# Node input loads and output stores moved from the SP queue to the Activation queue, with a shifted steady-state loop range

A Trainium2 kernel in raw Bass, reviewed for correctness before it was run.

## The reference

~~~python
import numpy as np
import jax
import jax.numpy as jnp
def _softmax(x, axis=-1):
    return jax.nn.softmax(x, axis=axis)
def _gelu(x):
    return jax.nn.gelu(x, approximate=True)
def _silu(x):
    return jax.nn.silu(x)
def _sigmoid(x):
    return jax.nn.sigmoid(x)
def _layernorm(x, axis=-1, eps=1e-05):
    m = jnp.mean(x, axis=axis, keepdims=True)
    v = jnp.var(x, axis=axis, keepdims=True)
    return (x - m) / jnp.sqrt(v + eps)
def _scatter_add(tgt, idx, src, axis=0):
    return tgt.at[idx].add(src)
def _segment_sum(src, seg, n):
    return jax.ops.segment_sum(src, seg, n)
kernel_name = 'mk_gnn_preln_d1_gnn_r32_b36566'
def setup_inputs(seed: int=0):
    np.random.seed(seed)
    _w = jnp.asarray
    def _rec_inputs():
        import jax
        import jax.numpy as jnp
        _gk = jax.random.key(seed)
        x = -0.000202 + 1 * jax.random.normal(jax.random.fold_in(_gk, 1), (50000, 128), jnp.float32)
        src = jax.random.randint(jax.random.fold_in(_gk, 2), (25000,), 0, 50000, jnp.int32)
        dst = jax.random.randint(jax.random.fold_in(_gk, 3), (25000,), 0, 50000, jnp.int32)
        _o = jnp.argsort(dst, stable=True)
        src = src[_o]
        dst = dst[_o]
        edge_attr_32 = 0.000279952 + 1.00013 * jax.random.normal(jax.random.fold_in(_gk, 11), (25000, 32), jnp.float32)
        node_vec = jax.random.uniform(jax.random.fold_in(_gk, 13), (50000,), jnp.float32, 0.0, 0.999884)
        return (x, src, dst, edge_attr_32, node_vec)
    x, src, dst, edge_attr_32, node_vec = _rec_inputs()
    def _L0_gnn_setup():
        import jax, jax.numpy as jnp
        import numpy as np
        N_NODES = 50000
        N_EDGES = 20000
        HIDDEN = 128
        EDGE_DIM = 32
        def _init_linear(key, fan_in, fan_out):
            kw, kb = jax.random.split(key)
            bound = 1.0 / np.sqrt(fan_in)
            W = jax.random.uniform(kw, (fan_in, fan_out), jnp.float32, -bound, bound)
            b = jax.random.uniform(kb, (fan_out,), jnp.float32, -bound, bound)
            return (W, b)
        def _layernorm(x, gamma, beta, eps=1e-05):
            mu = jnp.mean(x, axis=-1, keepdims=True)
            var = jnp.mean(jnp.square(x - mu), axis=-1, keepdims=True)
            return (x - mu) * jax.lax.rsqrt(var + eps) * gamma + beta
        key = jax.random.key(seed)
        ks = jax.random.split(key, 10)
        node_features = jax.random.normal(ks[0], (N_NODES, HIDDEN), jnp.float32)
        edge_index = jax.random.randint(ks[1], (2, N_EDGES), 0, N_NODES, jnp.int64)
        edge_features = jax.random.normal(ks[2], (N_EDGES, EDGE_DIM), jnp.float32)
        coordination = jax.random.uniform(ks[3], (N_NODES,), jnp.float32)
        msg_in = 2 * HIDDEN + EDGE_DIM + 2
        upd_in = 2 * HIDDEN + 1
        mW1, mb1 = _init_linear(ks[4], msg_in, HIDDEN)
        mW2, mb2 = _init_linear(ks[5], HIDDEN, HIDDEN)
        uW1, ub1 = _init_linear(ks[6], upd_in, HIDDEN)
        uW2, ub2 = _init_linear(ks[7], HIDDEN, HIDDEN)
        ln_gamma = jnp.ones((HIDDEN,), jnp.float32)
        ln_beta = jnp.zeros((HIDDEN,), jnp.float32)
        return {'node_features': node_features, 'edge_index': edge_index, 'edge_features': edge_features, 'coordination': coordination, 'mW1': mW1, 'mb1': mb1, 'mW2': mW2, 'mb2': mb2, 'uW1': uW1, 'ub1': ub1, 'uW2': uW2, 'ub2': ub2, 'ln_gamma': ln_gamma, 'ln_beta': ln_beta}
    _L0_gnn_all = _L0_gnn_setup()
    _L0_gnn_in = {k: v for k, v in _L0_gnn_all.items() if k in ('mW1', 'mb1', 'mW2', 'mb2', 'uW1', 'ub1', 'uW2', 'ub2', 'ln_gamma', 'ln_beta')}
    del _L0_gnn_all
    return {'x': x, 'src': src, 'dst': dst, 'edge_attr_32': edge_attr_32, 'node_vec': node_vec, 'L0_gnn_mW1': _L0_gnn_in['mW1'], 'L0_gnn_mb1': _L0_gnn_in['mb1'], 'L0_gnn_mW2': _L0_gnn_in['mW2'], 'L0_gnn_mb2': _L0_gnn_in['mb2'], 'L0_gnn_uW1': _L0_gnn_in['uW1'], 'L0_gnn_ub1': _L0_gnn_in['ub1'], 'L0_gnn_uW2': _L0_gnn_in['uW2'], 'L0_gnn_ub2': _L0_gnn_in['ub2'], 'L0_gnn_ln_gamma': _L0_gnn_in['ln_gamma'], 'L0_gnn_ln_beta': _L0_gnn_in['ln_beta']}
def reference(x, src, dst, edge_attr_32, node_vec, L0_gnn_mW1, L0_gnn_mb1, L0_gnn_mW2, L0_gnn_mb2, L0_gnn_uW1, L0_gnn_ub1, L0_gnn_uW2, L0_gnn_ub2, L0_gnn_ln_gamma, L0_gnn_ln_beta):
    import jax
    import jax.numpy as jnp
    def _L0_gnn_ref(node_features, edge_index, edge_features, coordination, mW1, mb1, mW2, mb2, uW1, ub1, uW2, ub2, ln_gamma, ln_beta):
        import jax, jax.numpy as jnp
        import numpy as np
        N_NODES = 50000
        N_EDGES = 20000
        HIDDEN = 128
        EDGE_DIM = 32
        def _init_linear(key, fan_in, fan_out):
            kw, kb = jax.random.split(key)
            bound = 1.0 / np.sqrt(fan_in)
            W = jax.random.uniform(kw, (fan_in, fan_out), jnp.float32, -bound, bound)
            b = jax.random.uniform(kb, (fan_out,), jnp.float32, -bound, bound)
            return (W, b)
        def _layernorm(x, gamma, beta, eps=1e-05):
            mu = jnp.mean(x, axis=-1, keepdims=True)
            var = jnp.mean(jnp.square(x - mu), axis=-1, keepdims=True)
            return (x - mu) * jax.lax.rsqrt(var + eps) * gamma + beta
        n_nodes = node_features.shape[0]
        src, dst = (edge_index[0], edge_index[1])
        edge_input = jnp.concatenate([node_features[src], node_features[dst], edge_features, coordination[src][:, None], coordination[dst][:, None]], axis=-1)
        h = jax.nn.silu(edge_input @ mW1 + mb1)
        messages = h @ mW2 + mb2
        aggregated = jax.ops.segment_sum(messages, dst, num_segments=n_nodes)
        update_input = jnp.concatenate([node_features, aggregated, coordination[:, None]], axis=-1)
        u = jax.nn.silu(update_input @ uW1 + ub1)
        upd = u @ uW2 + ub2
        return _layernorm(node_features + upd, ln_gamma, ln_beta)
    edge_index = jnp.stack([src, dst])
    h = jnp.maximum(_layernorm(x, axis=-1), 0.0)
    x = x + _L0_gnn_ref(h, edge_index, edge_attr_32, node_vec, L0_gnn_mW1, L0_gnn_mb1, L0_gnn_mW2, L0_gnn_mb2, L0_gnn_uW1, L0_gnn_ub1, L0_gnn_uW2, L0_gnn_ub2, L0_gnn_ln_gamma, L0_gnn_ln_beta)
    return x
_drawn_inputs = setup_inputs
def setup_inputs(seed=0):
    import zlib
    import numpy as np
    out = dict(_drawn_inputs(seed))
    spreads = {'L0_gnn_ln_gamma': (1.0, 0.2), 'L0_gnn_ln_beta': (0.0, 0.1)}
    factors = {'edge_attr_32': 8.0,
     'node_vec': 8.0,
     'L0_gnn_mW1': 5.093,
     'L0_gnn_mb1': 34.836,
     'L0_gnn_mW2': 4.941,
     'L0_gnn_mb2': 51.506,
     'L0_gnn_ub1': 6.929}
    for name, (base, spread) in spreads.items():
        noise = np.random.default_rng([zlib.crc32(name.encode()), seed]).standard_normal(out[name].shape)
        drawn = base * np.exp(spread * noise) if base else spread * noise
        out[name] = jnp.asarray(drawn.astype(out[name].dtype))
    for name, factor in factors.items():
        out[name] = (out[name] * factor).astype(out[name].dtype)
    return out
~~~

## The kernel before

This version passed the check below.

Parts that the change does not touch are left out, as marked.

~~~python
from contextlib import ExitStack
import concourse.bass as bass
from concourse import mybir
P = 128
H = 128
EDGE_DIM = 32
NODES = 50000
EDGES = 25000
EPS = 1e-5
E_TILES = 4
E_STEP = E_TILES * P
EDGE_STEPS = -(-EDGES // E_STEP)
EDGES_PAD = EDGE_STEPS * E_STEP
EDGE_PAIRS = -(-EDGE_STEPS // 2)
EDGE_COLS = EDGES_PAD // P
N_TILES = 8
N_STEP = N_TILES * P
NODE_STEPS = -(-NODES // N_STEP)
NODES_PAD = NODE_STEPS * N_STEP
NODE_BLOCKS = NODE_STEPS * N_TILES
ROW = H + 1
FEAT = EDGE_DIM + 2
COORDS = 2 * E_TILES
MSG_ROW = H + 1
WINDOW = 112
SEARCH = 256
PER_LANE = 4
LANES = NODE_BLOCKS // PER_LANE
LANE_EDGES = PER_LANE * E_STEP // N_TILES
SEEN = LANE_EDGES + 2 * SEARCH
MSG_ROWS = EDGES_PAD + P
NO_NODE = NODES_PAD + N_STEP
TABLE_STEPS = -(-(NO_NODE + 1 + P) // N_STEP)
TABLE_ROWS = TABLE_STEPS * N_STEP
DUMMY = TABLE_ROWS - P
POOL_TILES = 6
RING = 4
NODE_LAG = 4
BEFORE_FLAG = 1
MAGIC = 0x5F3759DF
ROOT_SCALE, ROOT_A, ROOT_B = 0.7233932484367724, (-3.0692141, 2.756387), (-0.65370209, 0.8934843)
C_IDENT, C_LOWER = 0, P
C_BOUND = 2 * P
C_SEARCH = C_BOUND + PER_LANE + 1
C_BASE = C_SEARCH + PER_LANE + 1
C_DUMMY = C_BASE + NODE_BLOCKS
C_COLS = C_DUMMY + 1
WHOLE, EDGES_ONLY, NODES_ONLY = "whole", "edges", "nodes"
def wait(eng, semaphore, count):
    if isinstance(count, int) and count <= 0:
        return
    eng.wait_ge(semaphore, count)
def wait_apart(eng, semaphore, count, passed):
    if isinstance(count, int) and count <= 0:
        return
    eng.wait_ge(semaphore, count)
# ... lines 57 to 66 left out
class Iteration:
    def __init__(self, mode, phase, quarter):
# ... lines 69 to 71 left out
        self.edges, self.nodes = mode != NODES_ONLY, mode != EDGES_ONLY
        self.lag = NODE_LAG if mode == WHOLE else RING
    def _step(self, shift, steps, present):
        n = self.n + shift
        if not present or (isinstance(n, int) and not 0 <= n < steps):
            return None
        return Step(n, self.phase + shift, self.quarter)
    def edge(self, shift):
        return self._step(shift, EDGE_STEPS, self.edges)
    def node(self, shift):
        return self._step(shift - self.lag, NODE_STEPS, self.nodes)
    def edges_upto(self, shift):
        if not self.edges:
            return EDGE_STEPS
        n = self.n + shift + 1
        return min(max(n, 0), EDGE_STEPS) if isinstance(n, int) else n
    def nodes_upto(self, shift):
        if not self.nodes:
            return 0
        n = self.n - self.lag + shift + 1
        return min(max(n, 0), NODE_STEPS) if isinstance(n, int) else n
    def begins_nodes(self):
        return isinstance(self.n, int) and self.n == (BEFORE_FLAG if self.mode == WHOLE else 0)
    def stats_before(self):
        return self.n + (EDGE_STEPS - 1 if self.mode == NODES_ONLY else 0)
PIPELINES = {WHOLE: (9, 45, NODE_STEPS + NODE_LAG + 2),
             EDGES_ONLY: (8, 44, EDGE_STEPS + 3),
             NODES_ONLY: (8, 48, NODE_STEPS + RING + 2)}
def run_pipeline(eng, mode, body, begin=0):
    first, last, total = PIPELINES[mode]
    for n in range(begin, first):
        body(Iteration(mode, n % RING, n // RING))
    with eng.Fori(first // RING, last // RING) as quarter:
        for phase in range(first % RING, first % RING + RING):
            body(Iteration(mode, phase, quarter))
    for n in range(last, total):
        body(Iteration(mode, n % RING, n // RING))
def gnn_layer(nc, rows, x_steps, ends, dst_all, dst_seen, attr, node_vec, mW1, mb1, mW2, mb2, uW1, ub1, uW2, ub2,
              gamma, beta, consts, iota_row, out):
    f32, bf16, i32 = mybir.dt.float32, mybir.dt.bfloat16, mybir.dt.int32
    ALU, ACT, AX = mybir.AluOpType, mybir.ActivationFunctionType, mybir.AxisListType
    ends_v = ends.rearrange("(s p) c -> s p c", p=P)
    attr_v = attr.rearrange("(s f) c -> s f c", f=EDGE_DIM)
    x_v = x_steps.rearrange("(s p) (j f) -> s p j f", p=P, j=N_TILES)
    out_v = out.rearrange("(s p) (j f) -> s p j f", p=P, j=N_TILES)
    coord_v = node_vec.rearrange("(s o j p) -> s o j p", o=1, j=N_TILES, p=P)
    msgs = nc.dram_tensor("msgs", (MSG_ROWS, MSG_ROW), f32, kind="Internal").ap()
    msgs_v = msgs[0:EDGES_PAD, :].rearrange("(s p t) f -> s p t f", p=P, t=E_TILES)
    first_dram = nc.dram_tensor("first_dram", (LANES, PER_LANE), i32, kind="Internal").ap()
    table = nc.dram_tensor("table", (TABLE_ROWS, H), f32, kind="Internal").ap()
# ... lines 122 to 124 left out
    with ctx:
        def sb(name, shape, dt=f32):
            return ctx.enter_context(nc.sbuf_tensor(name, shape, dt))
        def pb(name, shape, dt=f32):
            return ctx.enter_context(nc.psum_tensor(name, shape, dt))
        def sem(name):
            return ctx.enter_context(nc.semaphore(name))
# ... lines 132 to 161 left out
        msg = [sb(f"msg{b}", [P, E_TILES, MSG_ROW]) for b in range(RING)]
        x_in = [sb(f"x_in{b}", [P, N_TILES, H]) for b in range(RING)]
        x_beta = [sb(f"x_beta{b}", [P, N_TILES, H]) for b in range(RING)]
        x_norm = [sb(f"x_norm{b}", [P, N_TILES, H]) for b in range(2)]
# ... lines 166 to 170 left out
        centred = sb("centred", [P, N_TILES, H])
        y_out = [sb(f"y_out{b}", [P, N_TILES, H]) for b in range(2)]
        NS = 3 * N_TILES
        stats = sb("stats", [P, NS, 6])
# ... lines 175 to 205 left out
        msg_stored = [sem(f"msg_stored{b}") for b in range(RING)]
        x_loaded = [sem(f"x_loaded{b}") for b in range(RING)]
        coord_loaded = [sem(f"coord_loaded{b}") for b in range(2)]
        msg_loaded = [[sem(f"msg_loaded{b}{h}") for h in range(2)] for b in range(2)]
        stored = [sem(f"stored{b}") for b in range(2)]
        dst_copied, ends_norm_ready = sem("dst_copied"), sem("ends_norm_ready")
        ends_transposed, ends_copied = sem("ends_transposed"), sem("ends_copied")
        hidden_e_summed, hidden_e_ready = sem("hidden_e_summed"), sem("hidden_e_ready")
        msg_summed, msg_ready = sem("msg_summed"), sem("msg_ready")
        x_beta_low_ready, x_beta_high_ready, x_norm_ready = sem("x_beta_low_ready"), sem("x_beta_high_ready"), sem("x_norm_ready")
        x_transposed, x_copied = sem("x_transposed"), sem("x_copied")
        match_ready, iota_loaded = sem("match_ready"), sem("iota_loaded")
        hidden_n_summed, hidden_n_ready = sem("hidden_n_summed"), sem("hidden_n_ready")
        update_summed, centred_ready, out_ready = sem("update_summed"), sem("centred_ready"), sem("out_ready")
        y_mean_ready, half_out = sem("y_mean_ready"), sem("half_out")
        ends_stats, x_stats, y_stats = sem("ends_stats"), sem("x_stats"), sem("y_stats")
        stat_ops, rstd_ready = sem("stat_ops"), sem("rstd_ready")
# ... lines 223 to 231 left out
        N_FOLD, N_WEIGHTS, N_LATE = 6, 5, 2
        def run_steps(eng, body, scatter=None, after_first=None):
# ... lines 234 to 238 left out
            with eng.If(flag > 0):
                run_pipeline(eng, WHOLE, body, BEFORE_FLAG)
            with eng.Else():
                run_pipeline(eng, EDGES_ONLY, body, BEFORE_FLAG)
# ... lines 243 to 246 left out
        def _(sp):
            def load_edges(s):
                b = s.slot
                for past in (b, b + 1):
                    wait_apart(sp, gathered[past], s.fills4 * 32 * E_TILES, sp_passed)
                wait_apart(sp, dst_copied, s.n - RING + 2, sp_passed)
                sp.dma_start(end_idx[b // 2][:, :, :, :].rearrange("p s t c -> p (s t c)"), ends_v[s.pair()]).then_inc(edge_loaded[b // 2], 16)
            def load_attr(s):
                b = s.slot
                wait_apart(sp, hidden_e_summed, s.n - RING + 2, sp_passed)
                sp.dma_start(feat_t[b // 2][0:EDGE_DIM, :, :].rearrange("f s e -> f (s e)"), attr_v[s.pair()]).then_inc(attr_loaded[b // 2], 16)
            def move_coords(s):
                b = s.slot
                wait_apart(sp, coords_copied, s.n + 1, sp_passed)
                wait_apart(sp, hidden_e_summed, s.n - RING + 1, sp_passed)
                for side in range(2):
                    sp.dma_start(feat_t[b // 2][EDGE_DIM + side:EDGE_DIM + side + 1, b % 2, :].rearrange("o (t p) -> o t p", p=P),
                                 coords[b][side * E_TILES:(side + 1) * E_TILES, :]).then_inc(coords_moved[b], 16)
            def load_nodes(k):
                b = k.slot
                wait_apart(sp, x_norm_ready, k.n - RING + 1, sp_passed)
                wait_apart(sp, x_beta_low_ready, k.n - RING + 1, sp_passed)
                wait_apart(sp, x_beta_high_ready, k.n - RING + 1, sp_passed)
                sp.dma_start(x_in[b][:, :, :], x_v[k.n]).then_inc(x_loaded[b], 16)
            def store_nodes(k):
                wait_apart(sp, out_ready, k.n + 1, sp_passed)
                if isinstance(k.n, int) and k.n == NODE_STEPS - 1:
                    tail = slice(N_TILES // 2, N_TILES)
                    sp.dma_start(out_v[k.n][:, tail, :], y_out[k.half][:, tail, :]).then_inc(stored[k.half], 16)
                else:
                    sp.dma_start(out_v[k.n], y_out[k.half][:, :, :]).then_inc(stored[k.half], 16)
            def body(it):
                soon, k, done, e, own = it.node(1), it.node(0), it.node(-2), it.edge(-2), it.edge(-1)
                def load_ahead():
                    if further := it.node(5):
                        if it.begins_nodes():
                            for n in range(further.n):
                                load_nodes(Step(n, n, 0))
                        load_nodes(further)
                def load_pairs():
                    if (s := it.edge(2)) and s.slot % 2 == 0:
                        load_edges(s)
                    if (s := it.edge(0)) and s.slot % 2 == 0:
                        load_attr(s)
                def store_messages():
                    if not e:
                        return
                    wait_apart(sp, dst_copied, e.n + 1, sp_passed)
                    wait_apart(sp, msg_ready, e.n + 1, sp_passed)
                    sp.dma_start(msgs_v[e.n], msg[e.slot][:, :, :]).then_inc(msg_stored[e.slot], 16)
                def load_row():
                    if not soon:
                        return
                    wait_apart(sp, hidden_n_summed, 2 * soon.n - 2, sp_passed)
                    sp.dma_start(match[soon.half][WINDOW:WINDOW + 1, :, :], coord_v[soon.n]).then_inc(coord_loaded[soon.half], 16)
                def find_windows():
                    if not soon or it.mode != WHOLE:
                        return None
                    if isinstance(soon.n, int) and soon.n == 0:
                        sp.wait_ge(first_loaded, 16)
                        sp.wait_ge(tail_cleared, 16)
                        sp.wait_ge(msg_stored[0], 16)
                    return [sp.value_load(first_edge[0:1, bass.ds(N_TILES * soon.n + j, 1)]) for j in range(N_TILES)]
                def load_windows(firsts):
                    if not soon:
                        return
                    if it.mode == WHOLE:
                        if past := it.edge(2 - NODE_LAG):
                            wait_apart(sp, msg_stored[past.slot], 16 * (past.fills4 + 1), sp_passed)
                        for j in range(N_TILES):
                            sp.dma_start(msg_in[soon.half][0:WINDOW, j, :], msgs[bass.ds(firsts[j], WINDOW), :]).then_inc(
                                msg_loaded[soon.half][2 * j // N_TILES], 16)
                        return
                    if isinstance(soon.n, int) and soon.n == 0:
                        sp.wait_ge(lone_scattered, 16 * EDGE_COLS)
                    sp.dma_start(agg_in[soon.half][:, :, :], table_v[soon.n]).then_inc(agg_loaded[soon.half], 16)
                if not k:
                    load_ahead()
                    if own:
                        move_coords(own)
                    load_pairs()
                    firsts = find_windows()
                    store_messages()
                    load_row()
                    load_windows(firsts)
                else:
                    if own:
                        move_coords(own)
                    store_messages()
                    load_row()
                    load_windows(find_windows())
                    load_ahead()
                    load_pairs()
                if done:
                    if isinstance(done.n, int) and done.n == NODE_STEPS - 1:
                        sp.wait_ge(half_out, 1)
                        sp.dma_start(out_v[done.n][:, 0:N_TILES // 2, :], y_out[done.half][:, 0:N_TILES // 2, :]).then_inc(stored[done.half], 16)
                    store_nodes(done)
            def scatter():
                sp.wait_ge(first_loaded, 16)
                sp.wait_ge(tail_cleared, 16)
                for b in range(RING):
                    sp.wait_ge(msg_stored[b], 16 * len(range(b, EDGE_STEPS, RING)))
                with sp.Fori(0, TABLE_STEPS) as s:
                    sp.dma_start(table_clear[s], zeros[:, :, :]).then_inc(table_cleared, 16)
                with sp.Fori(0, EDGE_COLS) as i:
                    sp.wait_ge(lone_scattered, 16 * i)
                    sp.dma_start(lone_msg[:, :], msgs[bass.ds(P * i, P), :]).then_inc(lone_loaded, 16)
                    sp.dma_start(lone_own[:, :], dst_all.rearrange("(i p o) -> i p o", p=P, o=1)[i]).then_inc(lone_loaded, 16)
                    sp.dma_start(lone_dst[:, :], dst_all.rearrange("(i p) -> i p", p=P)[bass.ds(i, 1), :].broadcast_to([P, P])).then_inc(lone_loaded, 16)
            load_edges(Step(0, 0, 0))
            sp.dma_start(seen[:, :], dst_seen).then_inc(seen_loaded, 16)
            sp.dma_start(const[:, :], consts).then_inc(consts_loaded, 16)
            sp.wait_ge(zeros_made, 1)
            sp.dma_start(msgs[EDGES_PAD:MSG_ROWS, :], zeros[:, 0:2, :].rearrange("p a b -> p (a b)")[:, 0:MSG_ROW]).then_inc(tail_cleared, 16)
            sp.wait_ge(first_ready, 1)
            sp.dma_start(first_dram, first_i[:, :]).then_inc(first_stored, 16)
            sp.wait_ge(first_stored, 16)
            sp.dma_start(first_edge[:, :], first_dram.rearrange("(o a) b -> o (a b)", o=1)).then_inc(first_loaded, 16)
            run_steps(sp, body, scatter)
            for b in range(2):
                sp.wait_ge(stored[b], 16 * ((NODE_STEPS + 1 - b) // 2 + (b == (NODE_STEPS - 1) % 2)))
        @block.gpsimd
        def _(pool):
# ... lines 371 to 376 left out
            def body(it):
                new, later = it.edge(0), it.node(2)
                if new:
                    wait_apart(pool, edge_loaded[new.slot // 2], (new.fills4 + 1) * 16, pool_passed)
                    wait_apart(pool, ends_norm_ready, new.n - RING + 1, pool_passed)
                    wait_apart(pool, coords_turned, new.n - RING + 1, pool_passed)
                    for t in range(E_TILES):
                        gather(new, t, 0, ends_in[new.slot][:, 0, t, :])
                        gather(new, t, 1, ends_in[new.slot][:, 1, t, :])
                if later and it.node(0):
                    pool.wait_ge(x_loaded[later.slot], 16 * (later.fills4 + 1))
                    if isinstance(later.n, int) and later.n == 2:
                        pool.wait_ge(late_loaded, 16 * N_LATE)
                    wait(pool, out_ready, later.n - RING + 1)
                    if isinstance(later.n, int) and later.n == 2:
                        pool.wait_ge(x_beta_low_ready, 2)
                    else:
                        wait(pool, match_ready, 2 * later.n - 2)
                    nc.gpsimd.tensor_tensor(x_beta[later.slot][:, 0:POOL_TILES, :], x_in[later.slot][:, 0:POOL_TILES, :],
                                            beta_row[:, :, :].broadcast_to([P, POOL_TILES, H]), ALU.add).then_inc(x_beta_low_ready, 1)
            def scatter():
                pool.wait_ge(table_cleared, 16 * TABLE_STEPS)
# ... lines 399 to 412 left out
        def _(pe):
            def cols(t):
                return slice(t * P, (t + 1) * P)
            pe.wait_ge(consts_loaded, 16)
            pe.wait_ge(worst_ready, 1)
# ... lines 418 to 429 left out
            def body(it):
                near, k, own, e = it.node(1), it.node(0), it.edge(-1), it.edge(-2)
                def begin_messages():
                    if not e:
# ... lines 434 to 447 left out
                def turn_nodes(edges_copied):
                    if not near:
                        return
                    pe.wait_ge(x_norm_ready, near.n + 1)
                    wait(pe, x_copied, near.n)
                    wait(pe, ends_copied, edges_copied)
# ... lines 454 to 485 left out
                pe.wait_ge(coord_loaded[k.half], 16 * (k.fills2 + 1))
                if isinstance(k.n, int) and k.n == 0:
                    pe.wait_ge(coord_rows_loaded, 32)
                if it.mode == NODES_ONLY:
                    pe.wait_ge(agg_loaded[k.half], 16 * (k.fills2 + 1))
                for half in range(2):
                    tiles = range(half * E_TILES, (half + 1) * E_TILES)
                    bank = slice(half * E_STEP, (half + 1) * E_STEP)
                    wait(pe, hidden_n_ready, 2 * k.n - 1 + half)
                    nc.tensor.matmul(ps_hid[:, bank], w_node[:, :], h_t[k.half][:, bank], start=True, stop=False)
                    pe.wait_ge(match_ready, 2 * k.n + 1 + half)
                    for j in tiles:
                        last = nc.tensor.matmul(ps_hid[:, cols(j)], msg_in[k.half][0:WINDOW + 1, j, 0:H], match[k.half][0:WINDOW + 1, j, :],
                                                start=False, stop=j == tiles[-1] and it.mode == WHOLE)
                        if it.mode == NODES_ONLY:
                            last = nc.tensor.matmul(ps_hid[:, cols(j)], agg_in[k.half][:, j, :], ident, is_transpose=True,
# ... lines 502 to 521 left out
        def _(act):
            for dst, source in (
                    (w_msg[:, :], mW2), (w_agg[:, :], uW1[H:2 * H, :]), (w_node[:, :], uW1[0:H, :]),
                    (mb2_col[:, :], mb2.rearrange("(p o) -> p o", o=1)),
                    (b2_col[:, :], ub2.rearrange("(p o) -> p o", o=1)),
                    (ub1_col[:, :], ub1.rearrange("(p o) -> p o", o=1))):
                act.dma_start(dst, source).then_inc(fold_loaded, 16)
            for dst, source in (
                    (w_src[:, :], mW1[0:H, :]), (w_dst[:, :], mW1[H:2 * H, :]),
                    (w_feat[:, :], mW1[2 * H:2 * H + FEAT, :]),
                    (mb1_col[:, :], mb1.rearrange("(p o) -> p o", o=1)), (w_out[:, :], uW2)):
                act.dma_start(dst, source).then_inc(weights_loaded, 16)
            for b in range(2):
                act.dma_start(msg_in[b][WINDOW:WINDOW + 1, :, 0:H],
                              uW1[2 * H:2 * H + 1, :].rearrange("(o j) n -> o j n", j=1).broadcast_to([1, N_TILES, H])).then_inc(coord_rows_loaded, 16)
            act.wait_ge(fold_loaded, 16 * N_FOLD)
            nc.scalar.activation(spare[:, :], mb2_col[:, :], ACT.Silu)
            act.wait_ge(weights_multiplied, 1)
            nc.scalar.activation(w_msg_t[:, :], ps_t[:, 0:P], ACT.Copy).then_inc(weights_copied, 1)
            act.wait_ge(weights_multiplied, 2)
            nc.scalar.activation(w_fold[:, :], ps_hid[:, 0:P], ACT.Copy)
            nc.scalar.activation(fold_bias[:, 0, :], ps_hid[:, E_STEP:E_STEP + P], ACT.Copy).then_inc(weights_copied, 1)
            act.wait_ge(node_bias_ready, 1)
            act.wait_ge(weights_loaded, 16 * N_WEIGHTS)
            def body(it):
                later, near, k, own, e = it.node(2), it.node(1), it.node(0), it.edge(-1), it.edge(-2)
                was = (it.phase - 1) % RING
                def norm(dst, source, c, function=ACT.Identity):
                    return nc.scalar.activation(dst, source, function, bias=minus[was][:, c:c + 1], scale=rstd[was][:, c:c + 1])
                def activate_edges():
                    if not e:
                        return
                    act.wait_ge(hidden_e_summed, e.n + 1)
                    wait(act, msg_summed, e.n)
                    nc.scalar.activation(hidden_e[:, :], ps_e[:, :], ACT.Silu, bias=mb1_col[:, :]).then_inc(hidden_e_ready, 1)
                def copy_coords():
                    if not own:
                        return
                    act.wait_ge(coords_turned, own.n + 1)
                    wait(act, hidden_e_summed, own.n - RING + 1)
                    nc.scalar.activation(coords[own.slot][:, :], ps_f[0:COORDS, 0:P], ACT.Copy).then_inc(coords_copied, 1)
                def copy_nodes():
                    if not near:
                        return
                    act.wait_ge(x_transposed, near.n + 1)
                    wait(act, update_summed, 2 * near.n - 2)
                    nc.scalar.activation(h_t[near.half][:, :], ps_t[:, :], ACT.Identity, bias=b2_col[:, :]).then_inc(x_copied, 1)
                def evict_messages():
                    if not e:
                        return
                    act.wait_ge(msg_summed, e.n + 1)
                    wait(act, msg_stored[e.slot], 16 * e.fills4)
                    nc.scalar.activation(msg[e.slot][:, :, 0:H], ps_e[:, :].rearrange("p (t h) -> p t h", t=E_TILES), ACT.Copy).then_inc(msg_ready, 1)
                def norm_ends():
                    if not own:
                        return
                    act.wait_ge(edge_loaded[own.slot // 2], (own.fills4 + 1) * 16)
                    wait(act, msg_stored[own.slot], 16 * own.fills4)
                    nc.scalar.activation(msg[own.slot][:, :, H:H + 1], end_idx[own.slot // 2][:, own.slot % 2, :, 1:2], ACT.Copy).then_inc(dst_copied, 1)
                    act.wait_ge(rstd_ready, 2 * it.stats_before())
                    act.wait_ge(gathered[own.slot], (own.fills4 + 1) * 32 * E_TILES)
                    wait(act, ends_transposed, own.n - 1)
                    for t in range(E_TILES):
                        norm(ends_norm[own.half][:, t, :], ends_in[own.slot][:, 0, t, 0:H], t)
                        last = norm(ends_norm[own.half][:, E_TILES + t, :], ends_in[own.slot][:, 1, t, 0:H], E_TILES + t)
                    last.then_inc(ends_norm_ready, 1)
                def copy_ends():
                    if not own:
                        return
                    act.wait_ge(ends_transposed, own.n + 1)
                    wait(act, hidden_e_summed, own.n)
                    nc.scalar.activation(ends_t[:, :], ps_t[:, :], ACT.Relu).then_inc(ends_copied, 1)
                def norm_nodes():
                    if not later:
                        return
                    act.wait_ge(rstd_ready, 2 * it.stats_before())
                    act.wait_ge(x_loaded[later.slot], 16 * (later.fills4 + 1))
                    wait(act, x_transposed, later.n - 1)
                    for j in range(N_TILES):
                        last = norm(x_norm[later.half][:, j, :], x_in[later.slot][:, j, :], 2 * E_TILES + j, ACT.Relu)
                    last.then_inc(x_norm_ready, 1)
                if not k:
                    copy_coords()
                    activate_edges()
                    norm_ends()
                    copy_ends()
                    evict_messages()
                    copy_nodes()
                    norm_nodes()
                    return
                activate_edges()
                copy_coords()
                copy_nodes()
                evict_messages()
                norm_ends()
                for half in range(2):
                    bank = slice(half * E_STEP, (half + 1) * E_STEP)
                    act.wait_ge(hidden_n_summed, 2 * k.n + 1 + half)
                    wait(act, update_summed, 2 * k.n - 1 + half)
                    nc.scalar.activation(hidden_n[:, bank], ps_hid[:, bank], ACT.Silu, bias=node_bias[:, :]).then_inc(hidden_n_ready, 1)
                copy_ends()
                norm_nodes()
            run_steps(act, body)
        STAT_OPS = 10
        BIAS_AT = 32
        HALF = N_TILES // 2
        X_AT = 2 * E_TILES
        Y_AT = X_AT + N_TILES
        @block.vector
        def _(dve):
            V = nc.vector
            V.memset(worst[:, :], -1.0)
            V.memset(ones[:, :], 1.0).then_inc(search_ops, 1)
            dve.wait_ge(seen_loaded, 16)
            dve.wait_ge(consts_loaded, 16)
            dve.wait_ge(search_ops, 1)
            for g in range(PER_LANE + 1):
                at = g * (LANE_EDGES // PER_LANE)
                last = V.scalar_tensor_tensor(is_below[:, g, :], seen[:, at:at + 2 * SEARCH], bound[:, g:g + 1], ones[:, :],
                                              ALU.is_lt, ALU.mult, accum_out=below[:, g:g + 1])
            V.tensor_tensor(step_down[:, :], seen[:, SEARCH:SEARCH + LANE_EDGES], seen[:, SEARCH + 1:SEARCH + LANE_EDGES + 1],
                            ALU.subtract).then_inc(search_ops, 1)
            dve.wait_ge(search_ops, 2)
            V.tensor_tensor(first_f[:, :], below[:, :], search_from, ALU.add).then_inc(search_ops, 1)
            V.tensor_reduce(wrong[:, 0:1], step_down[:, :], AX.X, ALU.max)
            V.tensor_reduce(wrong[:, 1:2], below[:, :], AX.X, ALU.max)
# ... lines 648 to 670 left out
            def split_bias():
# ... lines 672 to 683 left out
                for part in range(3):
                    row = slice(BIAS_AT * part, BIAS_AT * part + 1)
                    last = V.tensor_copy(bias_rows[row, :, :], bias_part[part][row, :, :].broadcast_to([1, E_TILES, H]))
                last.then_inc(bias_split, 1)
            def body(it):
                new = it.edge(0)
                ahead, nxt, later, k, prev, done = it.node(4), it.node(3), it.node(2), it.node(0), it.node(-1), it.node(-2)
                b, was = it.phase % RING, (it.phase - 1) % RING
                def centre(j):
                    if not prev:
                        return
                    if j == 0:
                        dve.wait_ge(y_mean_ready, 2 * prev.n + 2)
                        wait(dve, out_ready, prev.n)
                        if isinstance(prev.n, int) and prev.n == 0:
                            dve.wait_ge(late_loaded, 16 * N_LATE)
                    last = V.scalar_tensor_tensor(centred[:, j, :], ps_upd[:, j * P:(j + 1) * P], y_mean[:, j:j + 1], gamma_row[:, 0, :],
# ... lines 701 to 703 left out
                def match_nodes(half):
                    if not k:
                        return
                    if it.mode == WHOLE:
                        dve.wait_ge(msg_loaded[k.half][half], 16 * HALF * (k.fills2 + 1))
                    if half == 0:
                        wait(dve, hidden_n_summed, 2 * k.n - 2)
                        if isinstance(k.n, int) and k.n == 0:
                            dve.wait_ge(iota_loaded, 16)
                    tiles = slice(half * HALF, (half + 1) * HALF)
                    V.scalar_tensor_tensor(match[k.half][0:WINDOW, tiles, :], iota[0:WINDOW, tiles, :],
                                           const[0:WINDOW, bass.ds(C_BASE + N_TILES * k.n, 1)],
                                           msg_in[k.half][0:WINDOW, tiles, H:H + 1].broadcast_to([WINDOW, HALF, P]),
                                           ALU.add, ALU.is_equal).then_inc(match_ready, 1)
                def finish(j):
                    if not done:
                        return
                    if j == 0:
                        dve.wait_ge(centred_ready, 2 * done.n + 2)
                        dve.wait_ge(rstd_ready, 2 * it.stats_before())
                        dve.wait_ge(x_beta_low_ready, done.n + 1)
                        dve.wait_ge(x_beta_high_ready, done.n + 1)
                        wait(dve, stored[done.half], 16 * done.fills2)
                    last = V.scalar_tensor_tensor(y_out[done.half][:, j, :], centred[:, j, :], rstd[was][:, Y_AT + j:Y_AT + j + 1],
                                                  x_beta[done.slot][:, j, :], ALU.mult, ALU.add)
                    if j == HALF - 1 and isinstance(done.n, int) and done.n == NODE_STEPS - 1:
                        last.then_inc(half_out, 1)
                    if j == N_TILES - 1:
                        last.then_inc(out_ready, 1)
                def add_beta():
                    if not later:
                        return
                    wait(dve, out_ready, later.n - RING + 1)
                    if isinstance(later.n, int) and later.n == 0:
                        dve.wait_ge(late_loaded, 16 * N_LATE)
                    if not k:
                        V.tensor_tensor(x_beta[later.slot][:, 0:POOL_TILES, :], x_in[later.slot][:, 0:POOL_TILES, :],
                                        beta_row[:, :, :].broadcast_to([P, POOL_TILES, H]), ALU.add).then_inc(x_beta_low_ready, 1)
                    V.tensor_tensor(x_beta[later.slot][:, POOL_TILES:, :], x_in[later.slot][:, POOL_TILES:, :],
                                    beta_row[:, :, :].broadcast_to([P, N_TILES - POOL_TILES, H]), ALU.add).then_inc(x_beta_high_ready, 1)
                def x_stat(n, j):
                    if not n:
                        return
                    if j == 0:
                        dve.wait_ge(x_loaded[n.slot], 16 * (n.fills4 + 1))
                    last = V.bn_stats(stats[:, X_AT + j, :], x_in[n.slot][:, j, :])
                    if j == N_TILES - 1:
                        last.then_inc(x_stats, 1)
# ... lines 752 to 764 left out
                def halve_means():
# ... lines 766 to 768 left out
                    V.tensor_scalar(y_mean[:, :], y_sum[:, :], 0.5, None, ALU.mult).then_inc(y_mean_ready, 1)
                late = prev and not new and not ahead
                def between(j):
                    if late:
                        centre(j)
                    else:
                        x_stat(ahead, j)
                if late:
# ... lines 777 to 782 left out
                    sum_means()
                else:
                    for j in range(N_TILES):
                        y_stat(j)
# ... lines 787 to 791 left out
                    for j in range(N_TILES):
                        centre(j)
                if nxt and it.begins_nodes():
                    for j in range(N_TILES):
                        x_stat(nxt, j)
# ... lines 797 to 807 left out
                base = it.stats_before() * STAT_OPS
                lo = 0 if new else X_AT if nxt else Y_AT
                hi = Y_AT + N_TILES if prev else Y_AT if nxt else X_AT
                at = slice(lo, hi)
# ... lines 812 to 847 left out
                wait(dve, ends_norm_ready, it.edges_upto(-RING))
                wait(dve, x_norm_ready, it.nodes_upto(-1))
                V.scalar_tensor_tensor(rstd[b][:, at], root_q[:, at], ROOT_B[1], root_r[:, at], ALU.add, ALU.mult).then_inc(rstd_ready, 1)
                dve.wait_ge(rstd_ready, 2 * it.stats_before() + 1)
# ... lines 852 to 867 left out
def kernel(x, src, dst, edge_attr_32, node_vec, L0_gnn_mW1, L0_gnn_mb1, L0_gnn_mW2, L0_gnn_mb2, L0_gnn_uW1,
# ... lines 869 to 909 left out
    args = [nc.dram_tensor(n, a.shape, mybir.dt.from_np(a.dtype), kind="ExternalInput").ap() for n, a in arrays.items()]
    out = nc.dram_tensor("out", (NODE_STEPS * P, N_TILES * H), mybir.dt.float32, kind="ExternalOutput").ap()
# ... lines 912 to 916 left out
~~~

## The change

The change takes the steady-state `x_in` loads and `y_out` stores off the SP instruction stream, which already carries the message stores, window loads and edge loads, and issues them from the Activation stream. SP keeps the first few node loads, made before node processing starts, and the split store of the final node step. Each Activation DMA waits on the same semaphores that SP used. The rolled part of the whole pipeline moves to iterations 12 to 47, so that it begins on a ring boundary.

~~~diff
--- before.py
+++ after.py
@@ -93,9 +93,9 @@
     def begins_nodes(self):
         return isinstance(self.n, int) and self.n == (BEFORE_FLAG if self.mode == WHOLE else 0)
     def stats_before(self):
         return self.n + (EDGE_STEPS - 1 if self.mode == NODES_ONLY else 0)
-PIPELINES = {WHOLE: (9, 45, NODE_STEPS + NODE_LAG + 2),
+PIPELINES = {WHOLE: (12, 48, NODE_STEPS + NODE_LAG + 2),
              EDGES_ONLY: (8, 44, EDGE_STEPS + 3),
              NODES_ONLY: (8, 48, NODE_STEPS + RING + 2)}
 def run_pipeline(eng, mode, body, begin=0):
     first, last, total = PIPELINES[mode]
@@ -267,15 +267,12 @@
                 wait_apart(sp, x_norm_ready, k.n - RING + 1, sp_passed)
                 wait_apart(sp, x_beta_low_ready, k.n - RING + 1, sp_passed)
                 wait_apart(sp, x_beta_high_ready, k.n - RING + 1, sp_passed)
                 sp.dma_start(x_in[b][:, :, :], x_v[k.n]).then_inc(x_loaded[b], 16)
-            def store_nodes(k):
+            def store_last(k):
                 wait_apart(sp, out_ready, k.n + 1, sp_passed)
-                if isinstance(k.n, int) and k.n == NODE_STEPS - 1:
-                    tail = slice(N_TILES // 2, N_TILES)
-                    sp.dma_start(out_v[k.n][:, tail, :], y_out[k.half][:, tail, :]).then_inc(stored[k.half], 16)
-                else:
-                    sp.dma_start(out_v[k.n], y_out[k.half][:, :, :]).then_inc(stored[k.half], 16)
+                tail = slice(N_TILES // 2, N_TILES)
+                sp.dma_start(out_v[k.n][:, tail, :], y_out[k.half][:, tail, :]).then_inc(stored[k.half], 16)
             def body(it):
                 soon, k, done, e, own = it.node(1), it.node(0), it.node(-2), it.edge(-2), it.edge(-1)
                 def load_ahead():
                     if further := it.node(5):
@@ -334,15 +331,13 @@
                         move_coords(own)
                     store_messages()
                     load_row()
                     load_windows(find_windows())
-                    load_ahead()
                     load_pairs()
-                if done:
-                    if isinstance(done.n, int) and done.n == NODE_STEPS - 1:
-                        sp.wait_ge(half_out, 1)
-                        sp.dma_start(out_v[done.n][:, 0:N_TILES // 2, :], y_out[done.half][:, 0:N_TILES // 2, :]).then_inc(stored[done.half], 16)
-                    store_nodes(done)
+                if done and not it.node(-1):
+                    sp.wait_ge(half_out, 1)
+                    sp.dma_start(out_v[done.n][:, 0:N_TILES // 2, :], y_out[done.half][:, 0:N_TILES // 2, :]).then_inc(stored[done.half], 16)
+                    store_last(done)
             def scatter():
                 sp.wait_ge(first_loaded, 16)
                 sp.wait_ge(tail_cleared, 16)
                 for b in range(RING):
@@ -544,9 +539,22 @@
             act.wait_ge(node_bias_ready, 1)
             act.wait_ge(weights_loaded, 16 * N_WEIGHTS)
             def body(it):
                 later, near, k, own, e = it.node(2), it.node(1), it.node(0), it.edge(-1), it.edge(-2)
+                further, done = it.node(5), it.node(-2)
                 was = (it.phase - 1) % RING
+                def load_nodes():
+                    if not further:
+                        return
+                    act.wait_ge(x_norm_ready, further.n - RING + 1)
+                    act.wait_ge(x_beta_low_ready, further.n - RING + 1)
+                    act.wait_ge(x_beta_high_ready, further.n - RING + 1)
+                    act.dma_start(x_in[further.slot][:, :, :], x_v[further.n]).then_inc(x_loaded[further.slot], 16)
+                def store_nodes():
+                    if not done:
+                        return
+                    act.wait_ge(out_ready, done.n + 1)
+                    act.dma_start(out_v[done.n], y_out[done.half][:, :, :]).then_inc(stored[done.half], 16)
                 def norm(dst, source, c, function=ACT.Identity):
                     return nc.scalar.activation(dst, source, function, bias=minus[was][:, c:c + 1], scale=rstd[was][:, c:c + 1])
                 def activate_edges():
                     if not e:
@@ -618,9 +626,12 @@
                     bank = slice(half * E_STEP, (half + 1) * E_STEP)
                     act.wait_ge(hidden_n_summed, 2 * k.n + 1 + half)
                     wait(act, update_summed, 2 * k.n - 1 + half)
                     nc.scalar.activation(hidden_n[:, bank], ps_hid[:, bank], ACT.Silu, bias=node_bias[:, :]).then_inc(hidden_n_ready, 1)
+                    if half == 0:
+                        store_nodes()
                 copy_ends()
+                load_nodes()
                 norm_nodes()
             run_steps(act, body)
         STAT_OPS = 10
         BIAS_AT = 32
~~~

## The check

The check is the build for the chip, then a run in the instruction-level simulator with its race detector on. The run must end, and the outputs must be finite and agree with the reference within bounds. The ways it can end:

A. it passes
B. a data race: two accesses to the same memory (SBUF, PSUM or DRAM) that nothing orders, a PSUM bank conflict among them
C. a semaphore race: a wait that different increments can meet, or an increment or clear that is not ordered with a wait and can change what the wait sees
D. deadlock or hang: instructions wait on each other for ever, whether the build finds the cycle, the simulator stops, or the run times out
E. NaN or inf turns up in an output or on the way
F. wrong values: finite, but they differ from the reference by more than the check allows
G. a read of memory that was never written or still holds another tile's data, or an access out of bounds
H. the build refuses the kernel: no space, an operand or instruction that the hardware rules do not allow, or a check of the builder such as low-precision accumulation
I. the chip stops the program with an error

## The review, before the run

Constants: `NODE_STEPS` is 49, `EDGE_STEPS` is 49 and the WHOLE lag is 4, so WHOLE runs n = 1..54 after the flag. `node(s)` is step n + s - 4.

**Loop range.** `Fori(3, 12)` with phases 0..3 covers n = 12..47, and 48..54 are unrolled. Inside the loop `_step` checks no bounds. `node(5)` reaches 48, the last node step. `edge(2)` is used only on even slots, so it reaches 48, which is pair 24 of 25. `edge(0)` reaches 47 and `node(-2)` starts at 6. Safe.

**Loads of `x_in`.** With no `k`, SP loads steps 0, 1, 2 at n = 1, step 3 at n = 2 and step 4 at n = 3. From n = 4, Activation loads `further.n` = k.n + 5, that is 5..48. Every step is loaded exactly once.

The three waits need k.n + 2. `x_norm_ready` has that from Activation's own previous iteration. `x_beta_low_ready` and `x_beta_high_ready` have it from the previous Pool and DVE iterations. The `x_stat` reads are ordered through `rstd_ready` before the normalisation.

`x_loaded[0]` receives step 4 from SP and step 8 from Activation. Step 8 waits for `x_norm_ready` of 5, which already needed step 4 to have landed. Safe.

**Mid-iteration wait on `out_ready`.** Activation waits for `done.n + 1` between the two Silu halves. The visible waits of `finish` are on `centred_ready`, `rstd_ready`, `x_beta_low_ready`, `x_beta_high_ready` and the store two steps earlier. None needs the second Silu, `copy_ends` or `norm_nodes` of the same iteration. The previous step's update was already summed before `copy_nodes` passed `update_summed`. No cycle is visible there.

**`y_out` reuse.** DVE waits for `stored[done.half]` at 16 × `fills2` before overwriting, and each store waits on `out_ready`, except SP's store of the first half of step 48, which waits on `half_out`. Ordering of the stores that exist is sound. The Trainium skill's DMA page says that SP and Activation DMAs share the same engines and that completion semaphores order them, so moving queues is legal in itself.

**Coverage of the stores.** This place deserves the least trust. Activation's `store_nodes()` sits only in the path with a valid `k`. The `if not k:` branch ends in `return` and calls no store. `k` exists for n = 4..52, so `done.n` = k.n - 2 gives Activation stores 0..46.

SP's remaining store is guarded by `if done and not it.node(-1)`. The drain iterations are:

- n = 52: k = 48, done = 46. Activation stores step 46.
- n = 53: k is None, `node(-1)` = 48, done = 47. Activation returns early, and SP's guard is false because step 48 is still valid.
- n = 54: `node(-1)` is None, done = 48. SP stores the two halves of step 48.

Step 47 is stored by nobody. The old SP code ran `store_nodes(done)` on every iteration with a `done`, including n = 53.

**Final semaphore count.** SP ends with `sp.wait_ge(stored[b], 16 * ((NODE_STEPS + 1 - b) // 2 + (b == (NODE_STEPS - 1) % 2)))`.

- b = 0: the wait is for 16 × 26 = 416. There are 24 Activation stores (0, 2, ..., 46) and two half stores, which give 416. Met.
- b = 1: the wait is for 16 × 24 = 384. There are 23 stores (1, 3, ..., 45), which give 368. No later instruction adds to `stored[1]`.

SP therefore blocks for ever after the other engines have finished. DVE does not stop earlier: `finish` of step 47 needs 16 × 23 = 368 on `stored[1]`, and step 48 needs 16 × 24 = 384 on `stored[0]`; both are met.

Were that final wait absent, 1024 output nodes would be left unwritten, but the run cannot end to be compared. NODES_ONLY has the same gap, since its lag and total are also 4 and 55.

**Numerics, shapes, dtypes.** The moved DMAs use the same access patterns and fp32 tiles. No arithmetic changed.

Chances: A 3%, B 2%, C 1%, D 90%, E 1%, F 1%, G 1%, H 1%, I 0%.

Forecast: D.

## The result

The version deadlocked.

~~~text
DeadlockException: Deadlock detected!
simulate(): machine quiescent with 5 timeline(s) still parked — deadlock:
  core 0 I-11870: parked on SemWait { wait: SyncWait { sync_type: semaphore, id: 152, ant_name: Some("stored1"), wait_mode: sem_ge_imm, wait_value: Some(384), wait_reg: None }, receive_overhead_ns: 0 }
  core 0 I-11876: parked on SemWait { wait: SyncWait { sync_type: semaphore, id: 97, ant_name: Some("barrier_Pool_Activation_PE_DVE_SP_release"), wait_mode: sem_ge_imm, wait_value: Some(1), wait_reg: None }, receive_overhead_ns: 4 }
  core 0 I-11878: parked on SemWait { wait: SyncWait { sync_type: semaphore, id: 97, ant_name: Some("barrier_Pool_Activation_PE_DVE_SP_release"), wait_mode: sem_ge_imm, wait_value: Some(1), wait_reg: None }, receive_overhead_ns: 12 }
  core 0 I-11880: parked on SemWait { wait: SyncWait { sync_type: semaphore, id: 97, ant_name: Some("barrier_Pool_Activation_PE_DVE_SP_release"), wait_mode: sem_ge_imm, wait_value: Some(1), wait_reg: None }, receive_overhead_ns: 11 }
  core 0 I-11884: parked on SemWait { wait: SyncWait { sync_type: semaphore, id: 96, ant_name: Some("barrier_Pool_Activation_PE_DVE_SP_gather"), wait_mode: sem_ge_imm, wait_value: Some(4), wait_reg: None }, receive_overhead_ns: 8 }
  The program has branches, so an instruction said to be still to come may never run.
  Core 0: SP is stuck at I-11870 (UnconditionalBranch, just after kernel.py:274): stored1 (Sem152) is 368 and must be >= 384. ACT I-7571 (DMACopy, kernel.py:556) would have added 16, but ACT has gone past it and it hasn't run.
  Core 0: PL is stuck at I-11884 (EventSemaphore, just after kernel.py:390): barrier_Pool_Activation_PE_DVE_SP_gather (Sem96) is 3 and must be >= 4. SP I-11881 (Drain) would add 1, but comes 1 instruction after I-11870, where SP is stuck.
  Core 0: ACT is stuck at I-11876 (EventSemaphore, just after kernel.py:629): barrier_Pool_Activation_PE_DVE_SP_release (Sem97) is 0 and must be >= 1. PL I-11885 (EventSemaphore) would add 4, but comes 1 instruction after I-11884, where PL is stuck.
  Core 0: PE is stuck at I-11878 (EventSemaphore, just after kernel.py:507): barrier_Pool_Activation_PE_DVE_SP_release (Sem97) is 0 and must be >= 1. PL I-11885 (EventSemaphore) would add 4, but comes 1 instruction after I-11884, where PL is stuck.
  Core 0: DVE is stuck at I-11880 (EventSemaphore, just after kernel.py:738): barrier_Pool_Activation_PE_DVE_SP_release (Sem97) is 0 and must be >= 1. PL I-11885 (EventSemaphore) would add 4, but comes 1 instruction after I-11884, where PL is stuck.
~~~

## The repair

A later version passed the same check. Against the failing version:

~~~diff
--- before.py
+++ after.py
@@ -88,19 +88,19 @@
     def nodes_upto(self, shift):
         if not self.nodes:
             return 0
         n = self.n - self.lag + shift + 1
         return min(max(n, 0), NODE_STEPS) if isinstance(n, int) else n
     def begins_nodes(self):
         return isinstance(self.n, int) and self.n == (BEFORE_FLAG if self.mode == WHOLE else 0)
     def stats_before(self):
         return self.n + (EDGE_STEPS - 1 if self.mode == NODES_ONLY else 0)
-PIPELINES = {WHOLE: (12, 48, NODE_STEPS + NODE_LAG + 2),
+PIPELINES = {WHOLE: (9, 45, NODE_STEPS + NODE_LAG + 2),
              EDGES_ONLY: (8, 44, EDGE_STEPS + 3),
              NODES_ONLY: (8, 48, NODE_STEPS + RING + 2)}
 def run_pipeline(eng, mode, body, begin=0):
     first, last, total = PIPELINES[mode]
     for n in range(begin, first):
         body(Iteration(mode, n % RING, n // RING))
     with eng.Fori(first // RING, last // RING) as quarter:
         for phase in range(first % RING, first % RING + RING):
             body(Iteration(mode, phase, quarter))
@@ -610,18 +610,20 @@
                     last.then_inc(x_norm_ready, 1)
                 if not k:
                     copy_coords()
                     activate_edges()
                     norm_ends()
                     copy_ends()
                     evict_messages()
                     copy_nodes()
                     norm_nodes()
+                    if it.node(-1):
+                        store_nodes()
                     return
                 activate_edges()
                 copy_coords()
                 copy_nodes()
                 evict_messages()
                 norm_ends()
                 for half in range(2):
                     bank = slice(half * E_STEP, (half + 1) * E_STEP)
                     act.wait_ge(hidden_n_summed, 2 * k.n + 1 + half)
~~~

## Which parts matter

Each of these was run through the same check:

- only the part of the repair at lines 97 to 97 (from `PIPELINES = {WHOLE: (12, 48, NODE_STEPS + NODE_LAG + 2),`) of the failing version: deadlocked, as before
- only the part of the repair at lines 619 to 619 (from `return`) of the failing version: passed the check

## Why

Node step 47 is computed but stored by no engine, and the last wait of the SP program counts on that store.

Before the change, SP ran `store_nodes(done)` on every iteration that had a `done`. After it, two places store output:

- On Activation, `store_nodes()` is called only under `if half == 0:`, in the path with a valid `k`. The branch `if not k:` ends in `return` without a store.
- On SP, the store stands under `if done and not it.node(-1):`.

With `NODE_STEPS` 49 and a lag of 4, `k` is n - 4 and `done` is n - 6. The last three iterations are:

- n = 52: `k` is 48 and `done` is 46. Activation stores step 46.
- n = 53: `k` is None, `node(-1)` is 48 and `done` is 47. Activation returns early and SP's guard is false, so no one stores.
- n = 54: `node(-1)` is None and `done` is 48. SP stores the two halves.

`stored[1]` receives the odd steps 1, 3, ..., 45, which is 23 stores and 23 × 16 = 368. The wait after `run_steps` asks for `16 * ((NODE_STEPS + 1 - b) // 2 + (b == (NODE_STEPS - 1) % 2))`, which for b = 1 is 16 × 24 = 384. `stored[0]` gets 24 whole stores and two halves, 416, which is what it asks for. The tool reports the same figures: "stored1 (Sem152) is 368 and must be >= 384".

In code order, SP's wait at I-11870 comes before SP's Drain, I-11881, which would add 1 to the barrier's gather semaphore. SP is stuck before that Drain. Pool, at I-11884, therefore sees 3 where it needs 4, and its release, I-11885, comes after that wait. Activation, PE and DVE are parked on the release. Those four are victims. There is no cycle among the engines: the 16 missing increments have no producer on the path that ran.

The tool adds that ACT I-7571 (kernel.py:556) "would have added 16, but ACT has gone past it and it hasn't run". Counted from the hunk header, line 556 is the `act.dma_start` in `store_nodes`. All 368 increments are accounted for by the 23 stores above, so a lost DMA is not needed to explain the figure. An instance of the store in a branch not taken would fit the tool's remark about branches, but the output does not establish that.

The cure is the part at `return`: `if it.node(-1):` followed by `store_nodes()`. At n = 53 it stores step 47, which brings `stored[1]` to 384 and writes the missing rows. At n = 54 the guard is false, so it does not repeat step 48, which SP writes. In the early iterations `node(-1)` is None, so nothing is added there. The guard is the counterpart of SP's `not it.node(-1)`. That part alone passed the check.

The `PIPELINES` line has nothing to do with the fault: restoring it alone still deadlocked. Iteration 53 is unrolled under both ranges. The evidence does not say why the range was also put back.

Nor does it show whether the run took WHOLE or NODES_ONLY. The count is the same in both, since each has a lag of 4 and a total of 55.

## On a chip

It would do harm on a chip: nothing in the program supplies the last 16 increments of `stored[1]`, so SP's final wait could not be met, and the 1024 output nodes of step 47 would be unwritten in any case. This rests on the code and on the Trainium skill's page on debugging hangs, which names an unsatisfiable semaphore wait as a cause of a kernel hang; the kernel was not run on a chip here.

## The review in hindsight

The review was right in letter, place and numbers. The step that decided it was to write out the drain iterations one by one, with `k`, `node(-1)` and `done` side by side: "n = 53: k is None, `node(-1)` = 48, done = 47. Activation returns early, and SP's guard is false because step 48 is still valid." That showed that the two guards, each reasonable alone, do not cover every step between them.

It then put the count into the final wait and reached 368 against 384 on `stored[1]`, the figures the tool printed. It also checked that DVE's own waits on `stored` for steps 47 and 48 are met, which places the hang at the end of SP's program and not earlier in `finish`.

It cleared the shifted loop range as safe. The runs agree that the range did not cause this hang: restoring it alone changed nothing, and the repair at `return` passed with the shifted range still in place.

## What to carry to other kernels

When work moves from one engine's stream to another, list for every step which engine now does it, above all in the first and last iterations, where early returns and guards split the paths. The guards on the two engines must together cover each step exactly once.

Then recount each semaphore that the moved DMAs feed against its final wait. A shortfall of one DMA's increment, here 16, can point to one transfer that was never issued, though a transfer that never completed can leave the same figure.

In a deadlock report, separate the engine parked on a data semaphore from those parked at the closing barrier.
